# A change to a kernel

A Trainium2 kernel in Tile. Each change is traced through the code before it is run; then its result is given, and at the end why.

## The inputs

The reference program's inputs, by name, type and shape:

~~~text
x: float32 [3125, 256]
src: int32 [53125]
dst: int32 [53125]
edge_type_16: int32 [53125]
edge_weight: float32 [53125]
L0_gnn_thetas: float32 [3, 256, 256]
L0_gnn_phis: float32 [3, 256, 256]
L0_gnn_gammas: float32 [3, 256]
L0_gnn_betas: float32 [3, 256]
L1_gnn_basis1: float32 [8, 256, 256]
L1_gnn_att1: float32 [16, 8]
L1_gnn_root1: float32 [256, 256]
L1_gnn_bias1: float32 [256]
L1_gnn_ln1_g: float32 [256]
L1_gnn_ln1_b: float32 [256]
L1_gnn_basis2: float32 [8, 256, 256]
L1_gnn_att2: float32 [16, 8]
L1_gnn_root2: float32 [256, 256]
L1_gnn_bias2: float32 [256]
L1_gnn_ln2_g: float32 [256]
L1_gnn_ln2_b: float32 [256]
L2_gnn_W: float32 [256, 256]
L2_gnn_b: float32 [256]
L3_gnn_Wqkv: float32 [256, 768]
L3_gnn_bqkv: float32 [768]
L3_gnn_ln_attn_g: float32 [256]
L3_gnn_ln_attn_b: float32 [256]
L3_gnn_ln_res_g: float32 [256]
L3_gnn_ln_res_b: float32 [256]
L3_gnn_W_in: float32 [256, 1024]
L3_gnn_b_in: float32 [1024]
L3_gnn_W_out: float32 [1024, 256]
L3_gnn_b_out: float32 [256]
~~~

## The kernel

This version passes the check below. Parts that the changes do not touch are left out, as marked.

~~~python
from contextlib import ExitStack
import numpy as np
import concourse.bass as bass
import concourse.tile as tile
from concourse import mybir
from concourse._compat import with_exitstack
F32 = mybir.dt.float32
BF = mybir.dt.bfloat16
I32 = mybir.dt.int32
AF = mybir.ActivationFunctionType
OP = mybir.AluOpType
AX = mybir.AxisListType
PSUM = bass.MemoryType.PSUM
DRAM = bass.MemoryType.DRAM
N = 3125
E = 53125
D = 256
T = 25
KS = [42, 24, 22, 21, 20, 20, 19, 18, 18, 17, 17, 17, 16, 16, 15, 15, 14, 14, 14, 13, 13, 12, 11, 10, 9]
NRS = [128] * 24 + [53]
SO = [sum(KS[:j]) for j in range(T)]
# ... lines 22 to 25 left out
KP = [k + 1 for k in KS]
# ... lines 27 to 41 left out
    if (KP[_j], NRS[_j]) not in MOFF:
# ... lines 43 to 48 left out
        kp, o, w = KP[j], MOFF[(KP[j], NRS[j])], WID[j]
# ... lines 50 to 58 left out
def bc(t, free, off=0, parts=None):
    a = t if isinstance(t, bass.AP) else t[:]
    p = list(a.ap[0])
    if parts is not None:
        p = [p[0], parts]
    return bass.AP(tensor=a.tensor, offset=a.offset + off, ap=[p] + [list(f) for f in free])
class Kern:
    def __init__(self, tc, ins, out, stop=None):
        self.tc, self.nc, self.i, self.out, self.stop = tc, tc.nc, ins, out, stop
        self.done = False
    def gather(self, out, table, idx, axis=0):
        self.nc.gpsimd.indirect_dma_start(
            out=out, out_offset=None, in_=table,
            in_offset=bass.IndirectOffsetOnAxis(ap=idx, axis=axis))
# ... lines 73 to 81 left out
        self.pos = self.cst.tile([128, S], I32, name="pos_nm")
        self.mask = self.cst.tile([128, S], F32, name="mask_nm")
# ... lines 84 to 91 left out
        self.x1t = self.dr.tile([T * 128, 256], F32, name="x1t")
        self.h1t = self.dr.tile([T * 128, 256], F32, name="h1t")
        self.yt = self.dr.tile([T * 128, 256], F32, name="yt")
        self.qvt = self.dr.tile([T * 128, 512], F32, name="qvt")
        self.kt = self.dr.tile([T * 128, 256], F32, name="kt")
        self.fl = [self.dr.tile([3, 128 * KP[j]], F32, name=f"fl{j}") for j in range(T)]
        self.xpc = ExitStack()
        xpp = self.xpc.enter_context(tc.tile_pool(name="xpp", bufs=1, side="right"))
        self.xp = [xpp.tile([128, D], F32, name=f"xp{j}") for j in range(T)]
# ... lines 101 to 125 left out
        with tc.tile_pool(name="fin", bufs=1) as fp, tc.tile_pool(name="finp", bufs=1, space=PSUM) as fpp:
# ... lines 127 to 135 left out
    def dump(self, tiles, key):
        if self.stop != key:
            return False
        for j in range(T):
            nr = NRS[j]
            self.scatter(tiles[j][:nr], j)
        self.done = True
        return True
    def scatter(self, src, j):
        nr = NRS[j]
        self.nc.gpsimd.indirect_dma_start(
            out=self.out, out_offset=bass.IndirectOffsetOnAxis(ap=self.nperm[:nr, j:j + 1], axis=0),
            in_=src, in_offset=None)
# ... lines 149 to 152 left out
        self.ident = cst.tile([128, 128], F32, name="ident")
# ... lines 154 to 162 left out
        self.ones = cst.tile([128, 128], F32, name="ones")
# ... lines 164 to 169 left out
        self.iop = cst.tile([128, 1], F32, name="iop")
        nc.gpsimd.iota(self.iop, pattern=[[0, 1]], base=0, channel_multiplier=1,
                       allow_small_or_imprecise_dtypes=True)
# ... lines 173 to 180 left out
        wp = ctx.enter_context(tc.tile_pool(name="w0", bufs=1))
        self.w0 = [wp.tile([128, 2, 512], F32, name=f"w0_{l}") for l in range(3)]
# ... lines 183 to 187 left out
        with tc.tile_pool(name="w0l", bufs=2) as lp, tc.tile_pool(name="w0p", bufs=2, space=PSUM) as pp:
# ... lines 189 to 200 left out
    def pre(self, ctx):
        nc, tc = self.nc, self.tc
        p = ctx.enter_context(tc.tile_pool(name="pre", bufs=1))
        pp = ctx.enter_context(tc.tile_pool(name="prep", bufs=2, space=PSUM))
# ... lines 205 to 234 left out
        zt = p.tile([1, PADF * 3], F32, name="zt")
# ... lines 236 to 242 left out
            tp = p2.tile([128, 2, 128], F32, name="tp")
# ... lines 244 to 256 left out
            pq = p2.tile([128, 256], F32, name="pq")
# ... lines 258 to 269 left out
        ep = pp.tile([128, T], F32, name="ep", tag="sm")
        nc.tensor.matmul(ep, self.uincl, cnt, start=True, stop=False)
        nc.tensor.matmul(ep, self.ones, cum, start=False, stop=True)
# ... lines 273 to 287 left out
        nc.vector.tensor_tensor(oh, bc(pay, [[5, T], [0, 64]], off=2), bc(self.iocb, [[0, T], [1, 64]]), OP.is_equal)
# ... lines 289 to 298 left out
        bp = pp.tile([128, 64], F32, name="bp", tag="sm")
        nc.tensor.matmul(bp, self.ustr, rr, start=True, stop=False)
        nc.tensor.matmul(bp, tb, self.ltstr, start=False, stop=True)
# ... lines 302 to 335 left out
        nc.vector.tensor_copy(self.key, ip_s[:, 2])
        t0 = self.tabs[0]
# ... lines 338 to 353 stand in the diff
            nc.vector.scalar_tensor_tensor(kc, self.key, 3.0, self.kcb, OP.mult, OP.add)
            nc.vector.tensor_scalar(f[:, T:2 * T], kc, float(3 * PADF), None, OP.is_gt)
            with tc.tile_pool(name="chk", bufs=1) as cp:
# ... lines 357 to 387 left out
                ps = tp_.tile([128, 2, 128], F32, name="tp")
# ... lines 389 to 392 left out
        def fetch(j):
            K, nr = KS[j], NRS[j]
            blk = bp.tile([128, KS[0] + 1, 3], F32, name="blk")
            tot = (2 * PADF + E) * 3
            w = (K + 1) * 3
            view = self.etab[0:tot // w * w].rearrange("(a b) -> a b", b=w)
            self.gather(blk[:nr, :K + 1].rearrange("p a b -> p (a b)"), view, self.idxb[:nr, j:j + 1], axis=1)
            m = self.mask[:nr, SO[j]:SO[j] + K]
            nc.vector.tensor_scalar(m, self.ioc[:nr, :K], self.key[:nr, j:j + 1], float(K + 1), OP.add, OP.is_ge)
            d = bp.tile([128, KS[0]], F32, name="dsel")
# ... lines 403 to 431 stand in the diff
                et = ep.tile([16, 1024], F32, name="et16")
# ... lines 433 to 447 stand in the diff
            if l == 0:
                fetch(0)
# ... lines 450 to 473 stand in the diff
                        nc.vector.tensor_tensor(acc[:nr, :g], prev[:nr, :g, :256], t[:nr, :g, :256], OP.max)
                        if g < 4:
# ... lines 476 to 504 stand in the diff
            sc = st.tile([128, 2, 2], F32, name=f"sc{l}")
            ve = st.tile([128, 2], F32, name=f"ve{l}")
# ... lines 507 to 510 left out
            nc.vector.tensor_tensor(ve, mv[:, :, 0], sc[:, 0], OP.mult)
            nc.vector.tensor_tensor(sc[:, 1], self.bet[:, l], ve, OP.subtract)
            for c0 in range(0, N, 512):
# ... lines 514 to 551 stand in the diff
        mv = pool.tile([128, 2], F32, name="ln_mv", bufs=4)
        rs = pool.tile([128, 1], F32, name="ln_rs", bufs=4)
        nc.vector.bn_stats(st[:nr], u)
# ... lines 555 to 560 stand in the diff
        nc = self.nc
# ... lines 562 to 568 stand in the diff
        return t
    def L1(self, ctx):
        nc, tc = self.nc, self.tc
        wp = ctx.enter_context(tc.tile_pool(name="l1w", bufs=1))
        em = wp.tile([128, MTOT], F32, name="emask")
        nc.scalar.dma_start(em, self.i["emask"])
        basis, root, bias, lg, lb = [], [], [], [], []
        for li in (1, 2):
# ... lines 577 to 589 left out
        w2 = wp.tile([128, 2, 256], F32, name="w2")
        nc.scalar.dma_start(w2, self.i["L2_gnn_W"].rearrange("(k p) o -> p k o", p=128))
        rc = wp.tile([128, T], F32, name="rc")
        nc.vector.tensor_scalar(rc, self.key, 1.0, None, OP.add)
        self.dinv = self.cst.tile([128, T], F32, name="dinv")
# ... lines 595 to 605 stand in the diff
                K, kp, nr, nch, wd = KS[j], KP[j], NRS[j], NCH[j], WID[j]
                mv = wk.tile([128, mvw], F32, name="mv")
                o = MOFF[(kp, nr)]
                nc.vector.tensor_tensor(
                    mv[:, :nch * wd * 8].rearrange("p (c w b) -> p c w b", c=nch, w=wd),
                    bc(em, [[wd, nch], [1, wd], [0, 8]], off=o),
                    bc(self.coef, [[16, nch], [0, wd], [1, 8]], off=CO[j] * 16 + li * 8), OP.mult)
                halves = [(0, min(nr, 64))] + ([(64, nr)] if nr > 64 else [])
                zt = [zp_.tile([128, 2, 512], F32, name="z") for _ in halves]
# ... lines 615 to 624 stand in the diff
                    n0, n1 = WIN[j][c]
                    for q, (a, b) in enumerate(halves):
# ... lines 627 to 629 left out
                        for h in range(2):
                            off = (c * wd + s0 - n0) * 8
                            nc.tensor.matmul(zt[q][:, h, (s0 - a) * 8:(s1 - a) * 8], g[:, h * 128:(h + 1) * 128],
                                             mv[:, off:off + (s1 - s0) * 8],
# ... lines 634 to 674 stand in the diff
        wq = wp.tile([128, 2, 768], F32, name="wq")
        nc.scalar.dma_start(wq, self.i["L3_gnn_Wqkv"].rearrange("(k p) o -> p k o", p=128))
        bq = wp.tile([1, 768], F32, name="bq")
        nc.scalar.dma_start(bq, self.i["L3_gnn_bqkv"].rearrange("(a b) -> a b", a=1))
        b2 = self.bcl(wp, "b2", self.i["L2_gnn_b"])
        ag = self.bcl(wp, "ag", self.i["L3_gnn_ln_attn_g"])
        ab = self.bcl(wp, "ab", self.i["L3_gnn_ln_attn_b"])
# ... lines 682 to 687 left out
        bi = wp.tile([128, 8], F32, name="bi")
        with nc.allow_non_contiguous_dma(reason="small"):
# ... lines 690 to 702 stand in the diff
                    g = gp.tile([128, 4, 256], F32, name="g2")
                    for k in range(min(4, K - k0)):
# ... lines 705 to 799 stand in the diff
        NT = 25
        big = ctx.enter_context(tc.tile_pool(name="sb", bufs=1))
# ... lines 802 to 809 left out
        xs = big.tile([P, NT, 256], F32, name="s_x")
        nc.sync.dma_start(xs, self.i["x"].rearrange("(t p) d -> p t d", p=P))
        dr = ctx.enter_context(tc.tile_pool(name="sdr", bufs=1, space=DRAM))
        tab = dr.tile([N, 256], F32, name="s_tab")
        htab = dr.tile([N, 4096], F32, name="s_h")
        qvt = dr.tile([N, 768], F32, name="s_qkv")
        scd = dr.tile([E, 8], F32, name="s_sc")
        mtd = dr.tile([N, 8], F32, name="s_m")
        ps2 = ctx.enter_context(tc.tile_pool(name="sps", bufs=2, space=PSUM))
        sm = ctx.enter_context(tc.tile_pool(name="ssm", bufs=2))
        dinv = big.tile([P, NT], F32, name="s_dinv")
# ... lines 821 to 826 left out
        def segsum(acc, width, build):
            with tc.tile_pool(name="sgg", bufs=2) as g, tc.tile_pool(name="sg1", bufs=1) as g1:
# ... lines 829 to 844 left out
        with tc.tile_pool(name="sl0", bufs=1) as b0:
            with ExitStack() as c1:
# ... lines 847 to 853 left out
                for l in range(3):
# ... lines 855 to 887 left out
                    for k in range(2):
                        nc.scalar.activation(hT[:, k], aT[:, k], AF.Relu, bias=sc[:, 1, k:k + 1], scale=sc[:, 0, k:k + 1])
            for t in range(NT):
                tp = ps2.tile([128, 2, 128], F32, name="s_tp")
# ... lines 892 to 898 stand in the diff
        with tc.tile_pool(name="sl1", bufs=1) as b1:
            nc.vector.tensor_copy(hs, xs)
            for li in (1, 2):
                with tc.tile_pool(name="sl1w", bufs=1) as bw, tc.tile_pool(name="sl1k", bufs=1) as bk:
# ... lines 903 to 927 left out
                with tc.tile_pool(name="sl1p", bufs=1) as bw, tc.tile_pool(name="sl1q", bufs=2) as bk:
# ... lines 929 to 937 left out
                    for t in range(NT):
# ... lines 939 to 945 left out
                        nc.vector.tensor_tensor(o15, o15, acc[:, t, :256], OP.add)
                        nc.vector.tensor_scalar(o15, o15, cnt[:, t:t + 1], None, OP.mult)
# ... lines 948 to 960 stand in the diff
            w2 = bw.tile([128, 2, 256], F32, name="s_w2")
            nc.sync.dma_start(w2, self.i["L2_gnn_W"].rearrange("(k p) o -> p k o", p=128))
# ... lines 963 to 972 left out
            for t in range(NT):
                u = bk.tile([P, 256], F32, name="s_u")
# ... lines 975 to 981 stand in the diff
            bq = self.bcl(bw, "s_bq", self.i["L3_gnn_bqkv"])
            ag = self.bcl(bw, "s_ag", self.i["L3_gnn_ln_attn_g"])
# ... lines 984 to 990 stand in the diff
                trn(h, ht)
                qk = bk.tile([P, 768], F32, name="s_qk")
# ... lines 993 to 1011 left out
            with tc.tile_pool(name="s_m1", bufs=1) as mp:
# ... lines 1013 to 1045 left out
        with tc.tile_pool(name="sl4", bufs=1) as bw, tc.tile_pool(name="sl4k", bufs=2) as bk:
# ... lines 1047 to 1056 left out
            for t in range(NT):
                rs = bk.tile([P, 8], F32, name="s_rs")
                nc.vector.tensor_scalar(rs, acc[:, t, 256:], 1e-30, None, OP.max)
                nc.vector.reciprocal(rs, rs)
                xx = bk.tile([P, 256], F32, name="s_xx")
                nc.vector.tensor_tensor(xx.rearrange("p (h d) -> p h d", d=32), acc[:, t, :256].rearrange("p (h d) -> p h d", d=32),
# ... lines 1063 to 1069 stand in the diff
                nc.vector.tensor_tensor(xx, xx, bo[:P], OP.add)
                yt = bk.tile([128, 2, P], F32, name="s_yt")
                trn(y, yt)
                gt = bk.tile([128, 8, P], F32, name="s_gt")
                for f in range(8):
                    ps = ps2.tile([128, 512], F32, name="s_ps")
                    for k in range(2):
                        nc.tensor.matmul(ps[:, :P], win[:, k, f * 128:(f + 1) * 128], yt[:, k], start=(k == 0), stop=(k == 1))
                    nc.scalar.activation(gt[:, f], ps[:, :P], AF.Gelu, bias=bi[:, f:f + 1])
                ps = ps2.tile([128, 512], F32, name="s_ps")
# ... lines 1080 to 1086 stand in the diff
_INS = ['x', 'src', 'dst', 'edge_type_16', 'edge_weight', 'L0_gnn_thetas', 'L0_gnn_phis', 'L0_gnn_gammas',
        'L0_gnn_betas', 'L1_gnn_basis1', 'L1_gnn_att1', 'L1_gnn_root1', 'L1_gnn_bias1', 'L1_gnn_ln1_g', 'L1_gnn_ln1_b',
# ... lines 1089 to 1105 left out
~~~

## The check

Each version is built for the chip and then run in the instruction-level simulator with its race detector on. The run must end, and the outputs must be finite and agree with the reference within bounds. A version can fail by a data race, a semaphore race, a deadlock, NaN or inf, wrong values, a read of memory that it has not written, or a refusal by the build. The simulator fills memory that was never written with NaN and refuses most reads of bytes that still belong to an earlier tile. Tile gives a tile its slot at its first write; tiles of one tag take their slots in the order in which the code first writes them, while other ready work may be reordered; a deadlock over slots is found when the kernel is built.

## Change 1, to the kernel above

~~~diff
--- before.py
+++ after.py
@@ -338,16 +338,36 @@
         nc.sync.dma_start(t0[:1536].rearrange("(c p) d -> p c d", p=128), pt[:, :12])
         nc.scalar.dma_start(t0[1536:3072].rearrange("(c p) d -> p c d", p=128), pt[:, 12:24])
         nc.scalar.dma_start(t0[3072:3125], pt[:53, 24])
+    def spawn(self, gen):
+        self.pend.append(gen)
+    def tick(self, n=1):
+        for _ in range(n):
+            for g in list(self.pend):
+                try:
+                    next(g)
+                except StopIteration:
+                    self.pend.remove(g)
+    def drain(self):
+        while self.pend:
+            self.tick()
     def L0(self, ctx):
         nc, tc = self.nc, self.tc
         bp = ctx.enter_context(tc.tile_pool(name="l0b", bufs=3))
-        gp = ctx.enter_context(tc.tile_pool(name="l0g", bufs=12))
+        gp = ctx.enter_context(tc.tile_pool(name="l0g", bufs=9))
         wk = ctx.enter_context(tc.tile_pool(name="l0w", bufs=2))
         st = ctx.enter_context(tc.tile_pool(name="l0s", bufs=1))
         pq_ = ctx.enter_context(tc.tile_pool(name="l0pq", bufs=2, space=PSUM))
         tp_ = ctx.enter_context(tc.tile_pool(name="l0tp", bufs=2, space=PSUM))
         pp_ = ctx.enter_context(tc.tile_pool(name="l0pp", bufs=3, space=PSUM))
-        blks, sels = {}, {}
+        ep = ctx.enter_context(tc.tile_pool(name="emp", bufs=2))
+        eps_ = ctx.enter_context(tc.tile_pool(name="emps", bufs=1, space=PSUM))
+        self.pend = []
+        blks, sels, fls = {}, {}, {}
+        att = st.tile([16, 16], F32, name="att")
+        nc.scalar.dma_start(att[:, :8], self.i["L1_gnn_att1"])
+        nc.scalar.dma_start(att[:, 8:], self.i["L1_gnn_att2"])
+        is15 = st.tile([16, 1], F32, name="is15")
+        nc.vector.tensor_scalar(is15, self.iop[:16], 15.0, None, OP.is_equal)
         def checks():
             f = self.flg
             kc = st.tile([128, T], F32, name="kc")
@@ -403,29 +423,38 @@
             sel = bp.tile([128, KS[0]], I32, name="sel")
             nc.vector.scalar_tensor_tensor(d[:nr, :K], blk[:nr, :K, 0], self.nf[:nr, j:j + 1], m, OP.subtract, OP.mult)
             nc.vector.tensor_scalar(sel[:nr, :K], d[:nr, :K], self.nf[:nr, j:j + 1], None, OP.add)
+            blks[j], sels[j] = blk, sel
+        def fetch2(j):
+            K, nr, blk = KS[j], NRS[j], blks[j]
             nc.vector.tensor_tensor(self.flg[:nr, j:j + 1], blk[:nr, K:K + 1, 0], self.nf[:nr, j:j + 1], OP.not_equal)
-            blks[j], sels[j] = blk, sel
+            fl = bp.tile([128, 3, KP[0]], F32, name="fl")
+            if nr < 128:
+                nc.vector.memset(fl, 0.0)
+            nc.vector.tensor_scalar(fl[:nr, 0, K:K + 1], self.iop[:nr], float(128 * j), None, OP.add)
+            nc.vector.tensor_copy(fl[:nr, 1, :K + 1], blk[:nr, :K + 1, 1])
+            nc.vector.tensor_tensor(fl[:nr, 2, :K], blk[:nr, :K, 2], self.mask[:nr, SO[j]:SO[j] + K], OP.mult)
+            nc.vector.tensor_copy(fl[:nr, 2, K:K + 1], blk[:nr, K:K + 1, 2])
+            fls[j] = fl
         def fetch_x(j):
             nr = NRS[j]
             self.gather(self.xp[j][:nr], self.i["x"], self.nperm[:nr, j:j + 1])
+            yield
+            yield
             tp = tp_.tile([128, 2, 128], F32, name="tp")
             for k in range(2):
                 nc.tensor.transpose(tp[:, k, :nr], self.xp[j][:nr, k * 128:(k + 1) * 128], self.ident[:nr, :nr])
+            yield
             nc.scalar.copy(self.xT[:, :, j * 128:j * 128 + nr], tp[:, :, :nr])
-        ep = ctx.enter_context(tc.tile_pool(name="emp", bufs=2))
-        eps_ = ctx.enter_context(tc.tile_pool(name="emps", bufs=1, space=PSUM))
-        att = st.tile([16, 16], F32, name="att")
-        nc.scalar.dma_start(att[:, :8], self.i["L1_gnn_att1"])
-        nc.scalar.dma_start(att[:, 8:], self.i["L1_gnn_att2"])
-        is15 = st.tile([16, 1], F32, name="is15")
-        nc.vector.tensor_scalar(is15, self.iop[:16], 15.0, None, OP.is_equal)
         def emprep(j):
             kp, nch, nr = KP[j], NCH[j], NRS[j]
             fl = self.fl[j]
             ema = ep.tile([KP[0], 128], F32, name="ema")
             nc.sync.dma_start(ema[:nch], fl[0:1, :nch * 128].rearrange("o (c e) -> (o c) e", e=128))
+            yield
+            yield
             ps = eps_.tile([128, 512], F32, name="emps")
             nc.tensor.transpose(ps[:, :nch], ema[:nch], self.ident[:nch, :nch])
+            yield
             nc.vector.tensor_copy(self.emi[:, CO[j]:CO[j] + nch], ps[:, :nch])
             for c0 in range(0, nch, 8):
                 g = min(8, nch - c0)
@@ -433,15 +462,47 @@
                 ew = ep.tile([16, 1024], F32, name="ew16")
                 nc.sync.dma_start(et[:, :g * 128], fl[1, c0 * 128:(c0 + g) * 128].partition_broadcast(16))
                 nc.sync.dma_start(ew[:, :g * 128], fl[2, c0 * 128:(c0 + g) * 128].partition_broadcast(16))
+                yield
                 nc.vector.scalar_tensor_tensor(et[:, :g * 128], et[:, :g * 128], self.iop[:16], ew[:, :g * 128], OP.is_equal, OP.mult)
                 q0 = (-(c0 * 128) + kp - 1) % kp
                 m = (g * 128 - q0 + kp - 1) // kp
                 v = bc(et, [[kp, m]], off=q0)
                 nc.vector.tensor_scalar(v, v, is15, None, OP.add)
+                yield
                 ps = eps_.tile([128, 512], F32, name="emps")
                 for c in range(g):
                     nc.tensor.matmul(ps[:, c * 16:c * 16 + 16], et[:, c * 128:c * 128 + 128], att, start=True, stop=True)
                 nc.scalar.copy(self.coef[:, CO[j] + c0:CO[j] + c0 + g].rearrange("p c b -> p (c b)"), ps[:, :g * 16])
+        def epil(l, j, acc, stat):
+            K, nr = KS[j], NRS[j]
+            pq = pq_.tile([128, 512], F32, name="pq")
+            for k in range(2):
+                nc.tensor.matmul(pq[:nr], self.xT[:, k, j * 128:j * 128 + nr], self.w0[l][:, k, :], start=(k == 0), stop=(k == 1))
+            nc.vector.tensor_tensor(acc[:nr, 0:2], acc[:nr, 0:2], acc[:nr, 2:4], OP.max)
+            nc.vector.tensor_tensor(acc[:nr, 0], acc[:nr, 0], acc[:nr, 1], OP.max)
+            yield
+            nc.vector.tensor_tensor(acc[:nr, 0], acc[:nr, 0], pq[:nr, :256], OP.max)
+            nc.vector.tensor_tensor(acc[:nr, 1], acc[:nr, 0], pq[:nr, 256:], OP.add)
+            yield
+            tp = tp_.tile([128, 2, 128], F32, name="tp")
+            for k in range(2):
+                nc.tensor.transpose(tp[:, k, :nr], acc[:nr, 1, k * 128:(k + 1) * 128], self.ident[:nr, :nr])
+            nc.scalar.activation(self.xT[:, :, j * 128:j * 128 + nr], tp[:, :, :nr], AF.Relu)
+            yield
+            for k in range(2):
+                nc.vector.bn_stats(stat[:, k, j], self.xT[:, k, j * 128:j * 128 + nr])
+        def x1gen(j):
+            nr = NRS[j]
+            tp = tp_.tile([128, 2, 128], F32, name="tp")
+            for k in range(2):
+                nc.tensor.transpose(tp[:nr, k, :], self.xT[:, k, j * 128:j * 128 + nr], self.ident)
+            yield
+            u = wk.tile([128, 256], F32, name="ptl", bufs=4)
+            nc.vector.tensor_tensor(u[:nr], tp[:nr].rearrange("p a b -> p (a b)"), self.xp[j][:nr], OP.add)
+            yield from self.ln(wk, u[:nr], self.xp[j][:nr], nr)
+            nc.sync.dma_start(self.x1t[j * 128:j * 128 + nr], self.xp[j][:nr])
+            yield
+            yield from self.tr(tp_, self.xp[j], self.xT[:, :, j * 128:j * 128 + nr], nr)
         for l in range(3):
             stat = st.tile([128, 2, T, 6], F32, name=f"stat{l}")
             rl = 257 if l == 0 else 256
@@ -450,24 +511,23 @@
                 fetch(1)
             for j in range(T):
                 K, nr = KS[j], NRS[j]
-                acc = wk.tile([128, 4, 256], F32, name="acc")
-                chunks = [(k, min(4, K - k)) for k in range(0, K, 4)]
+                if l == 0:
+                    if j + 2 < T:
+                        fetch(j + 2)
+                    self.spawn(fetch_x(j))
+                    fetch2(j)
+                if l == 1:
+                    self.spawn(emprep(j))
+                acc = wk.tile([128, 4, 256], F32, name="acc", bufs=3)
                 prev = None
-                if l == 0:
-                    fl = bp.tile([128, 3, KP[0]], F32, name="fl")
-                    if nr < 128:
-                        nc.vector.memset(fl, 0.0)
-                    nc.vector.tensor_scalar(fl[:nr, 0, K:K + 1], self.iop[:nr], float(128 * j), None, OP.add)
-                    nc.vector.tensor_copy(fl[:nr, 1, :K + 1], blks[j][:nr, :K + 1, 1])
-                    nc.vector.tensor_tensor(fl[:nr, 2, :K], blks[j][:nr, :K, 2], self.mask[:nr, SO[j]:SO[j] + K], OP.mult)
-                    nc.vector.tensor_copy(fl[:nr, 2, K:K + 1], blks[j][:nr, K:K + 1, 2])
-                for ci, (k0, g) in enumerate(chunks):
+                for ci, k0 in enumerate(range(0, K, 4)):
+                    g = min(4, K - k0)
                     t = gp.tile([128, 4, 257], F32, name="g")
                     for k in range(g):
                         idx = sels[j][:nr, k0 + k:k0 + k + 1] if l == 0 else self.pos[:nr, SO[j] + k0 + k:SO[j] + k0 + k + 1]
                         self.gather(t[:nr, k, :rl], self.tabs[l][:N], idx)
                     if l == 0:
-                        nc.scalar.copy(fl[:nr, 0, k0:k0 + g], t[:nr, :g, 256])
+                        nc.scalar.copy(fls[j][:nr, 0, k0:k0 + g], t[:nr, :g, 256])
                     if ci == 0:
                         prev = t
                     elif ci == 1:
@@ -476,29 +536,14 @@
                             nc.vector.tensor_copy(acc[:nr, g:], prev[:nr, g:, :256])
                     else:
                         nc.vector.tensor_tensor(acc[:nr, :g], acc[:nr, :g], t[:nr, :g, :256], OP.max)
+                    self.tick()
                 if l == 0:
-                    nc.vector.tensor_copy(self.pos[:nr, SO[j]:SO[j] + K], fl[:nr, 0, :K])
-                    nc.sync.dma_start(self.fl[j].rearrange("d (p k) -> p d k", p=128), fl[:, :, :K + 1])
-                    fetch_x(j)
-                    if j + 2 < T:
-                        fetch(j + 2)
-                pq = pq_.tile([128, 512], F32, name="pq")
-                for k in range(2):
-                    nc.tensor.matmul(pq[:nr], self.xT[:, k, j * 128:j * 128 + nr], self.w0[l][:, k, :], start=(k == 0), stop=(k == 1))
-                nc.vector.tensor_tensor(acc[:nr, 0:2], acc[:nr, 0:2], acc[:nr, 2:4], OP.max)
-                nc.vector.tensor_tensor(acc[:nr, 0], acc[:nr, 0], acc[:nr, 1], OP.max)
-                nc.vector.tensor_tensor(acc[:nr, 0], acc[:nr, 0], pq[:nr, :256], OP.max)
-                nc.vector.tensor_tensor(acc[:nr, 1], acc[:nr, 0], pq[:nr, 256:], OP.add)
-                tp = tp_.tile([128, 2, 128], F32, name="tp")
-                for k in range(2):
-                    nc.tensor.transpose(tp[:, k, :nr], acc[:nr, 1, k * 128:(k + 1) * 128], self.ident[:nr, :nr])
-                nc.scalar.activation(self.xT[:, :, j * 128:j * 128 + nr], tp[:, :, :nr], AF.Relu)
-                for k in range(2):
-                    nc.vector.bn_stats(stat[:, k, j], self.xT[:, k, j * 128:j * 128 + nr])
-                if l == 1:
-                    emprep(j)
-                if l == 0 and j == 3:
-                    checks()
+                    nc.vector.tensor_copy(self.pos[:nr, SO[j]:SO[j] + K], fls[j][:nr, 0, :K])
+                    nc.sync.dma_start(self.fl[j].rearrange("d (p k) -> p d k", p=128), fls[j][:, :, :K + 1])
+                    if j == 3:
+                        checks()
+                self.spawn(epil(l, j, acc, stat))
+            self.drain()
             mv = st.tile([128, 2, 2], F32, name=f"mv{l}")
             for k in range(2):
                 nc.vector.bn_aggr(mv[:, k], stat[:, k].rearrange("p a b -> p (a b)"))
@@ -514,38 +559,20 @@
                 c1 = min(c0 + 512, N)
                 for k in range(2):
                     nc.scalar.activation(self.xT[:, k, c0:c1], self.xT[:, k, c0:c1], AF.Relu, bias=sc[:, 1, k:k + 1], scale=sc[:, 0, k:k + 1])
-                if l < 2:
-                    for j in range(c0 // 128, (c1 + 127) // 128):
-                        nr = NRS[j]
+                for j in range(c0 // 128, (c1 + 127) // 128):
+                    nr = NRS[j]
+                    if l < 2:
                         pq = pp_.tile([128, 256], F32, name="pp")
                         for k in range(2):
                             nc.tensor.matmul(pq[:nr], self.xT[:, k, j * 128:j * 128 + nr], self.w0[l + 1][:, k, :256], start=(k == 0), stop=(k == 1))
                         ptl = wk.tile([128, 256], F32, name="ptl", bufs=4)
                         nc.vector.tensor_copy(ptl[:nr], pq[:nr])
                         nc.sync.dma_start(self.tabs[l + 1][j * 128:j * 128 + nr], ptl[:nr])
-            if l == 2 and self.stop != "h02":
-                for j in range(T):
-                    nr = NRS[j]
-                    tp = tp_.tile([128, 2, 128], F32, name="tp")
-                    for k in range(2):
-                        nc.tensor.transpose(tp[:nr, k, :], self.xT[:, k, j * 128:j * 128 + nr], self.ident)
-                    u = wk.tile([128, 256], F32, name="ptl", bufs=4)
-                    nc.vector.tensor_tensor(u[:nr], tp[:nr].rearrange("p a b -> p (a b)"), self.xp[j][:nr], OP.add)
-                    self.ln(wk, u[:nr], self.xp[j][:nr], nr)
-                    nc.sync.dma_start(self.x1t[j * 128:j * 128 + nr], self.xp[j][:nr])
-                    self.tr(tp_, self.xp[j], self.xT[:, :, j * 128:j * 128 + nr], nr)
-                self.dump(self.xp, "x1")
-            if self.stop == f"h0{l}":
-                for j in range(T):
-                    nr = NRS[j]
-                    tp = tp_.tile([128, 2, 128], F32, name="tp")
-                    for k in range(2):
-                        nc.tensor.transpose(tp[:nr, k, :], self.xT[:, k, j * 128:j * 128 + nr], self.ident)
-                    o = wk.tile([128, 256], F32, name="ptl", bufs=4)
-                    nc.vector.tensor_copy(o[:nr], tp[:nr].rearrange("p a b -> p (a b)"))
-                    self.scatter(o[:nr], j)
-                self.done = True
-                return
+                    else:
+                        self.spawn(x1gen(j))
+                        self.tick()
+            self.drain()
+        self.dump(self.xp, "x1")
     def ln(self, pool, u, out, nr):
         nc = self.nc
         st = pool.tile([128, 6], F32, name="ln_st", bufs=4)
@@ -555,6 +582,7 @@
         nc.vector.bn_aggr(mv[:nr], st[:nr])
         nc.vector.tensor_scalar(rs[:nr], mv[:nr, 1:2], EPS, None, OP.add)
         nc.scalar.activation(rs[:nr], rs[:nr], AF.Sqrt)
+        yield
         nc.vector.reciprocal(rs[:nr], rs[:nr])
         nc.vector.tensor_scalar(out, u, mv[:nr, 0:1], rs[:nr], OP.subtract, OP.mult)
     def tr(self, psp, src, dst, nr, name="tp"):
@@ -562,7 +590,11 @@
         tp = psp.tile([128, 2, 128], F32, name=name)
         for k in range(2):
             nc.tensor.transpose(tp[:, k, :nr], src[:nr, k * 128:(k + 1) * 128], self.ident[:nr, :nr])
+        yield
         nc.scalar.copy(dst, tp[:, :, :nr])
+    def lnf(self, *a):
+        for _ in self.ln(*a):
+            pass
     def bcl(self, pool, name, ap):
         t = pool.tile([128, ap.shape[0]], F32, name=name)
         self.nc.scalar.dma_start(t, ap.partition_broadcast(128))
@@ -595,11 +627,53 @@
         nc.scalar.activation(self.dinv, rc, AF.Sqrt)
         nc.vector.reciprocal(self.dinv, self.dinv)
         nc.vector.reciprocal(rc, rc)
-        gp = ctx.enter_context(tc.tile_pool(name="l1g", bufs=20))
+        gp = ctx.enter_context(tc.tile_pool(name="l1g", bufs=24))
         wk = ctx.enter_context(tc.tile_pool(name="l1k", bufs=2))
         zp_ = ctx.enter_context(tc.tile_pool(name="l1z", bufs=2, space=PSUM))
         yp_ = ctx.enter_context(tc.tile_pool(name="l1y", bufs=1, space=PSUM))
         mvw = max(NCH[j] * WID[j] * 8 for j in range(T))
+        def epil(li, j, zt, zs, halves):
+            nr = NRS[j]
+            q = len(halves) - 1
+            self.evac(zs, zt, halves, q)
+            y2 = yp_.tile([128, 256], F32, name="y2")
+            for h in range(2):
+                nc.tensor.matmul(y2[:nr], self.xT[:, h, j * 128:j * 128 + nr], root[li][:, h], start=(h == 0), stop=False)
+            nc.tensor.matmul(y2[:nr], self.ones[0:1, :nr], bias[li], start=False, stop=True)
+            yield
+            yp = yp_.tile([128, 256], F32, name="yp")
+            for b in range(8):
+                for h in range(2):
+                    nc.tensor.matmul(yp[:nr], zs[:, h, b, :nr], basis[li][:, b, h, :], start=(b + h == 0), stop=(b + h == 8))
+                if b == 3:
+                    yield
+            yield
+            t = wk.tile([128, 256], F32, name="t")
+            nc.scalar.activation(t[:nr], yp[:nr], AF.Copy, scale=rc[:nr, j:j + 1])
+            u = wk.tile([128, 256], F32, name="u")
+            nc.vector.tensor_tensor(u[:nr], t[:nr], y2[:nr], OP.add)
+            yield from self.ln(wk, u[:nr], t[:nr], nr)
+            nc.vector.tensor_tensor(t[:nr], t[:nr], lg[li][:nr], OP.mult)
+            nc.vector.tensor_tensor(t[:nr], t[:nr], lb[li][:nr], OP.add)
+            if li == 0:
+                hh = wk.tile([128, 256], F32, name="hh")
+                nc.scalar.activation(hh[:nr], t[:nr], AF.Relu)
+                nc.sync.dma_start(self.h1t[j * 128:j * 128 + nr], hh[:nr])
+                yield
+                yield from self.tr(yp_, hh, self.xT[:, :, j * 128:j * 128 + nr], nr)
+            else:
+                nc.vector.scalar_tensor_tensor(u[:nr], t[:nr], 0.0, self.xp[j][:nr], OP.max, OP.add)
+                yield from self.ln(wk, u[:nr], self.xp[j][:nr], nr)
+                yield
+                xt = wk.tile([128, 2, 128], F32, name="xt")
+                yield from self.tr(yp_, self.xp[j], xt[:, :, :nr], nr)
+                yw = yp_.tile([128, 256], F32, name="yw")
+                for h in range(2):
+                    nc.tensor.matmul(yw[:nr], xt[:, h, :nr], w2[:, h], start=(h == 0), stop=(h == 1))
+                yield
+                hh = wk.tile([128, 256], F32, name="hh")
+                nc.scalar.activation(hh[:nr], yw[:nr], AF.Copy, scale=self.dinv[:nr, j:j + 1])
+                nc.sync.dma_start(self.yt[j * 128:j * 128 + nr], hh[:nr])
         for li in range(2):
             table = (self.x1t, self.h1t)[li]
             for j in range(T):
@@ -615,10 +689,6 @@
                 first = [True, True]
                 zs = wk.tile([128, 2, 8, 128], F32, name="zs")
                 done = 0
-                def evac(q):
-                    a, b = halves[q]
-                    for h in range(2):
-                        nc.scalar.copy(zs[:, h, :, a:b], bc(zt[q], [[1, 8], [8, b - a]], off=h * 512))
                 for c in range(nch):
                     g = gp.tile([128, 256], F32, name="gx")
                     self.gather(g, table[:N], self.emi[:, CO[j] + c:CO[j] + c + 1])
@@ -634,41 +704,17 @@
                                              start=first[q], stop=True, skip_group_check=True)
                         first[q] = False
                     if done == 0 and len(halves) == 2 and n1 >= 64 and (c + 1 == nch or WIN[j][c + 1][0] >= 64):
-                        evac(0)
+                        self.evac(zs, zt, halves, 0)
                         done = 1
-                evac(len(halves) - 1)
-                yp = yp_.tile([128, 256], F32, name="yp")
-                for b in range(8):
-                    for h in range(2):
-                        nc.tensor.matmul(yp[:nr], zs[:, h, b, :nr], basis[li][:, b, h, :], start=(b + h == 0), stop=(b + h == 8))
-                y2 = yp_.tile([128, 256], F32, name="y2")
-                for h in range(2):
-                    nc.tensor.matmul(y2[:nr], self.xT[:, h, j * 128:j * 128 + nr], root[li][:, h], start=(h == 0), stop=False)
-                nc.tensor.matmul(y2[:nr], self.ones[0:1, :nr], bias[li], start=False, stop=True)
-                t = wk.tile([128, 256], F32, name="t")
-                nc.scalar.activation(t[:nr], yp[:nr], AF.Copy, scale=rc[:nr, j:j + 1])
-                u = wk.tile([128, 256], F32, name="u")
-                nc.vector.tensor_tensor(u[:nr], t[:nr], y2[:nr], OP.add)
-                self.ln(wk, u[:nr], t[:nr], nr)
-                nc.vector.tensor_tensor(t[:nr], t[:nr], lg[li][:nr], OP.mult)
-                nc.vector.tensor_tensor(t[:nr], t[:nr], lb[li][:nr], OP.add)
-                if li == 0:
-                    hh = wk.tile([128, 256], F32, name="hh")
-                    nc.scalar.activation(hh[:nr], t[:nr], AF.Relu)
-                    nc.sync.dma_start(self.h1t[j * 128:j * 128 + nr], hh[:nr])
-                    self.tr(yp_, hh, self.xT[:, :, j * 128:j * 128 + nr], nr)
-                else:
-                    nc.vector.scalar_tensor_tensor(u[:nr], t[:nr], 0.0, self.xp[j][:nr], OP.max, OP.add)
-                    self.ln(wk, u[:nr], self.xp[j][:nr], nr)
-                    xt = wk.tile([128, 2, 128], F32, name="xt")
-                    self.tr(yp_, self.xp[j], xt[:, :, :nr], nr)
-                    yw = yp_.tile([128, 256], F32, name="yp")
-                    for h in range(2):
-                        nc.tensor.matmul(yw[:nr], xt[:, h, :nr], w2[:, h], start=(h == 0), stop=(h == 1))
-                    hh = wk.tile([128, 256], F32, name="hh")
-                    nc.scalar.activation(hh[:nr], yw[:nr], AF.Copy, scale=self.dinv[:nr, j:j + 1])
-                    nc.sync.dma_start(self.yt[j * 128:j * 128 + nr], hh[:nr])
+                    if c % 2 == 1 or kp < 16:
+                        self.tick()
+                self.spawn(epil(li, j, zt, zs, halves))
+            self.drain()
         self.dump(self.xp, "x2")
+    def evac(self, zs, zt, halves, q):
+        a, b = halves[q]
+        for h in range(2):
+            self.nc.scalar.copy(zs[:, h, :, a:b], bc(zt[q], [[1, 8], [8, b - a]], off=h * 512))
     def L23(self, ctx):
         nc, tc = self.nc, self.tc
         wp = ctx.enter_context(tc.tile_pool(name="l3w", bufs=1))
@@ -690,13 +736,39 @@
             nc.scalar.dma_start(bi, self.i["L3_gnn_b_in"].rearrange("(k p) -> p k", p=128))
         bo = wp.tile([1, 256], F32, name="bo")
         nc.scalar.dma_start(bo, self.i["L3_gnn_b_out"].rearrange("(a b) -> a b", a=1))
+        self.pend = []
         with ExitStack() as c1:
             gp = c1.enter_context(tc.tile_pool(name="l2g", bufs=10))
             wk = c1.enter_context(tc.tile_pool(name="l2k", bufs=3))
             pp = c1.enter_context(tc.tile_pool(name="l2p", bufs=2, space=PSUM))
+            def epil2(j, acc):
+                nr = NRS[j]
+                u = wk.tile([128, 256], F32, name="u")
+                nc.vector.scalar_tensor_tensor(u[:nr], acc[:nr], self.dinv[:nr, j:j + 1], b2[:nr], OP.mult, OP.add)
+                nc.vector.scalar_tensor_tensor(u[:nr], u[:nr], 0.0, self.xp[j][:nr], OP.max, OP.add)
+                yield from self.ln(wk, u[:nr], self.xp[j][:nr], nr)
+                h = wk.tile([128, 256], F32, name="h")
+                yield from self.ln(wk, self.xp[j][:nr], h[:nr], nr)
+                nc.vector.tensor_tensor(h[:nr], h[:nr], ag[:nr], OP.mult)
+                nc.vector.tensor_tensor(h[:nr], h[:nr], ab[:nr], OP.add)
+                yield
+                ht = wk.tile([128, 2, 128], F32, name="ht")
+                yield from self.tr(pp, h, ht[:, :, :nr], nr)
+                qp = pp.tile([128, 768], F32, name="qp")
+                for a, b in ((0, 512), (512, 768)):
+                    for k in range(2):
+                        nc.tensor.matmul(qp[:nr, a:b], ht[:, k, :nr], wq[:, k, a:b], start=(k == 0), stop=False)
+                    nc.tensor.matmul(qp[:nr, a:b], self.ones[0:1, :nr], bq[:, a:b], start=False, stop=True)
+                yield
+                qs = wk.tile([128, 768], F32, name="qs")
+                nc.scalar.activation(qs[:nr, :256], qp[:nr, :256], AF.Copy, scale=1.0 / 16.0)
+                nc.scalar.copy(qs[:nr, 256:512], qp[:nr, 512:])
+                nc.scalar.copy(qs[:nr, 512:], qp[:nr, 256:512])
+                nc.sync.dma_start(self.qvt[j * 128:j * 128 + nr], qs[:nr, :512])
+                nc.sync.dma_start(self.kt[j * 128:j * 128 + nr], qs[:nr, 512:])
             for j in range(T):
                 K, nr = KS[j], NRS[j]
-                acc = wk.tile([128, 256], F32, name="acc")
+                acc = wk.tile([128, 256], F32, name="acc", bufs=4)
                 nc.sync.dma_start(acc[:nr], self.yt[j * 128:j * 128 + nr])
                 nc.vector.tensor_scalar(acc[:nr], acc[:nr], 2.0, None, OP.mult)
                 for k0 in range(0, K, 4):
@@ -705,95 +777,94 @@
                         s = SO[j] + k0 + k
                         self.gather(g[:nr, k], self.yt[:N], self.pos[:nr, s:s + 1])
                         nc.vector.scalar_tensor_tensor(acc[:nr], g[:nr, k], self.mask[:nr, s:s + 1], acc[:nr], OP.mult, OP.add)
-                u = wk.tile([128, 256], F32, name="u")
-                nc.vector.scalar_tensor_tensor(u[:nr], acc[:nr], self.dinv[:nr, j:j + 1], b2[:nr], OP.mult, OP.add)
-                nc.vector.scalar_tensor_tensor(u[:nr], u[:nr], 0.0, self.xp[j][:nr], OP.max, OP.add)
-                self.ln(wk, u[:nr], self.xp[j][:nr], nr)
-                h = wk.tile([128, 256], F32, name="h")
-                self.ln(wk, self.xp[j][:nr], h[:nr], nr)
-                nc.vector.tensor_tensor(h[:nr], h[:nr], ag[:nr], OP.mult)
-                nc.vector.tensor_tensor(h[:nr], h[:nr], ab[:nr], OP.add)
-                ht = wk.tile([128, 2, 128], F32, name="ht")
-                self.tr(pp, h, ht[:, :, :nr], nr)
-                qp = pp.tile([128, 768], F32, name="qp")
-                for a, b in ((0, 512), (512, 768)):
-                    for k in range(2):
-                        nc.tensor.matmul(qp[:nr, a:b], ht[:, k, :nr], wq[:, k, a:b], start=(k == 0), stop=False)
-                    nc.tensor.matmul(qp[:nr, a:b], self.ones[0:1, :nr], bq[:, a:b], start=False, stop=True)
-                qs = wk.tile([128, 768], F32, name="qs")
-                nc.scalar.activation(qs[:nr, :256], qp[:nr, :256], AF.Copy, scale=1.0 / 16.0)
-                nc.scalar.copy(qs[:nr, 256:512], qp[:nr, 512:])
-                nc.scalar.copy(qs[:nr, 512:], qp[:nr, 256:512])
-                nc.sync.dma_start(self.qvt[j * 128:j * 128 + nr], qs[:nr, :512])
-                nc.sync.dma_start(self.kt[j * 128:j * 128 + nr], qs[:nr, 512:])
+                    self.tick()
+                self.spawn(epil2(j, acc))
+            self.drain()
             if self.dump(self.xp, "x3"):
                 return
         gp = ctx.enter_context(tc.tile_pool(name="l3g", bufs=12))
         wk = ctx.enter_context(tc.tile_pool(name="l3k", bufs=2))
         pp = ctx.enter_context(tc.tile_pool(name="l3p", bufs=1, space=PSUM))
-        for j in range(T):
+        def score(own, vw, st, k0, gn, sc, nr):
+            pr = wk.tile([128, 4, 256], F32, name="pr", bufs=3)
+            nc.vector.tensor_tensor(pr[:nr, :gn], bc(vw, [[st, gn], [1, 256]], parts=nr), bc(own, [[0, gn], [1, 256]], off=512, parts=nr), OP.mult)
+            nc.vector.tensor_reduce(sc[:nr, k0:k0 + gn], pr[:nr, :gn].rearrange("p g (h d) -> p g h d", d=32), AX.X, OP.add)
+        def epil3(j, sc, mb, groups):
             K, nr = KS[j], NRS[j]
-            own = wk.tile([128, 768], F32, name="own")
-            nc.sync.dma_start(own[:nr, :512], self.qvt[j * 128:j * 128 + nr])
-            nc.sync.dma_start(own[:nr, 512:], self.kt[j * 128:j * 128 + nr])
-            mb = wk.tile([128, KS[0]], F32, name="mb")
-            nc.vector.tensor_scalar(mb[:nr, :K], self.mask[:nr, SO[j]:SO[j] + K], 1e30, -1e30, OP.mult, OP.add)
-            sc = wk.tile([128, KP[0], 8], F32, name="sc")
-            groups = []
-            for k0 in list(range(0, K, 4)) + [K]:
-                gn = min(4, K - k0) if k0 < K else 1
-                if k0 < K:
-                    g = gp.tile([128, 4, 512], F32, name="g3")
-                    for k in range(gn):
-                        s = SO[j] + k0 + k
-                        self.gather(g[:nr, k], self.qvt[:N], self.pos[:nr, s:s + 1])
-                    vw, st = g, 512
-                else:
-                    vw, st = own, 768
-                groups.append((vw, st, k0, gn))
-                pr = wk.tile([128, 4, 256], F32, name="pr", bufs=3)
-                nc.vector.tensor_tensor(pr[:nr, :gn], bc(vw, [[st, gn], [1, 256]], parts=nr), bc(own, [[0, gn], [1, 256]], off=512, parts=nr), OP.mult)
-                nc.vector.tensor_reduce(sc[:nr, k0:k0 + gn], pr[:nr, :gn].rearrange("p g (h d) -> p g h d", d=32), AX.X, OP.add)
             nc.vector.tensor_tensor(sc[:nr, :K], sc[:nr, :K], bc(mb, [[1, K], [0, 8]], parts=nr), OP.add)
             m = wk.tile([128, 3, 8], F32, name="m")
             nc.vector.tensor_reduce(m[:nr, 0], sc[:nr, :K + 1].rearrange("p k h -> p h k"), AX.X, OP.max)
             nc.vector.tensor_tensor(sc[:nr, :K + 1], sc[:nr, :K + 1], bc(m, [[0, K + 1], [1, 8]], parts=nr), OP.subtract)
             nc.scalar.activation(sc[:nr, :K + 1], sc[:nr, :K + 1], AF.Exp)
+            yield
             nc.vector.tensor_reduce(m[:nr, 1], sc[:nr, :K + 1].rearrange("p k h -> p h k"), AX.X, OP.add)
             nc.vector.reciprocal(m[:nr, 2], m[:nr, 1])
-            ap_ = pp.tile([128, 256], F32, name="ap")
-            for vw, st, k0, gn in groups:
+            ap_ = pp.tile([128, 256], F32, name="ap", bufs=2)
+            for gi, (vw, st, k0, gn) in enumerate(groups):
                 pr = wk.tile([128, 4, 256], F32, name="pr", bufs=3)
                 nc.vector.tensor_tensor(pr[:nr, :gn].rearrange("p g (h d) -> p g h d", d=32),
                                         bc(vw, [[st, gn], [32, 8], [1, 32]], off=256, parts=nr),
                                         bc(sc, [[8, gn], [1, 8], [0, 32]], off=k0 * 8, parts=nr), OP.mult)
                 for k in range(gn):
-                    nc.tensor.matmul(ap_[:nr], self.ident[:nr, :nr], pr[:nr, k], start=(k0 + k == 0), stop=(k0 + k == K))
-            xx = wk.tile([128, 256], F32, name="xx")
+                    nc.tensor.matmul(ap_[:nr], self.ident[:nr, :nr], pr[:nr, k], start=(gi == 0 and k == 0),
+                                     stop=(gi == len(groups) - 1 and k == gn - 1))
+                if gi % 2 == 1:
+                    yield
+            yield
+            xx = wk.tile([128, 256], F32, name="xx", bufs=3)
             nc.vector.tensor_tensor(xx[:nr].rearrange("p (h d) -> p h d", d=32), ap_[:nr].rearrange("p (h d) -> p h d", d=32),
                                     bc(m, [[1, 8], [0, 32]], off=16, parts=nr), OP.mult)
             nc.vector.tensor_tensor(xx[:nr], xx[:nr], self.xp[j][:nr], OP.add)
-            y = wk.tile([128, 256], F32, name="y")
-            self.ln(wk, xx[:nr], y[:nr], nr)
+            y = wk.tile([128, 256], F32, name="y", bufs=3)
+            yield from self.ln(wk, xx[:nr], y[:nr], nr)
             nc.vector.tensor_tensor(y[:nr], y[:nr], rg[:nr], OP.mult)
             nc.vector.tensor_tensor(y[:nr], y[:nr], rb[:nr], OP.add)
             nc.vector.tensor_tensor(xx[:nr], xx[:nr], self.xp[j][:nr], OP.add)
+            yield
             yt = wk.tile([128, 2, 128], F32, name="yt")
-            self.tr(pp, y, yt[:, :, :nr], nr)
+            yield from self.tr(pp, y, yt[:, :, :nr], nr)
             hp = pp.tile([128, 8, 128], F32, name="hp")
             gt = wk.tile([128, 8, 128], F32, name="gt")
             for f in range(8):
                 for k in range(2):
                     nc.tensor.matmul(hp[:, f, :nr], win[:, k, f * 128:(f + 1) * 128], yt[:, k, :nr], start=(k == 0), stop=(k == 1))
+                if f == 3:
+                    yield
+            yield
+            for f in range(8):
                 nc.scalar.activation(gt[:, f, :nr], hp[:, f, :nr], AF.Gelu, bias=bi[:, f:f + 1])
+            yield
             op = pp.tile([128, 256], F32, name="op")
             for f in range(8):
                 nc.tensor.matmul(op[:nr], gt[:, f, :nr], wout[:, f], start=(f == 0), stop=False)
             nc.tensor.matmul(op[:nr], self.ones[0:1, :nr], bo, start=False, stop=True)
+            yield
             nc.vector.tensor_tensor(y[:nr], op[:nr], xx[:nr], OP.add)
             fo = wk.tile([128, 256], F32, name="fo")
-            self.ln(wk, y[:nr], fo[:nr], nr)
+            yield from self.ln(wk, y[:nr], fo[:nr], nr)
+            yield
             self.scatter(fo[:nr], j)
+        for j in range(T):
+            K, nr = KS[j], NRS[j]
+            own = wk.tile([128, 768], F32, name="own", bufs=3)
+            nc.sync.dma_start(own[:nr, :512], self.qvt[j * 128:j * 128 + nr])
+            nc.sync.dma_start(own[:nr, 512:], self.kt[j * 128:j * 128 + nr])
+            mb = wk.tile([128, KS[0]], F32, name="mb", bufs=3)
+            nc.vector.tensor_scalar(mb[:nr, :K], self.mask[:nr, SO[j]:SO[j] + K], 1e30, -1e30, OP.mult, OP.add)
+            sc = wk.tile([128, KP[0], 8], F32, name="sc", bufs=3)
+            groups = [(own, 768, K, 1)]
+            score(own, own, 768, K, 1, sc, nr)
+            for k0 in range(0, K, 4):
+                gn = min(4, K - k0)
+                g = gp.tile([128, 4, 512], F32, name="g3")
+                for k in range(gn):
+                    s = SO[j] + k0 + k
+                    self.gather(g[:nr, k], self.qvt[:N], self.pos[:nr, s:s + 1])
+                groups.append((g, 2048 // 4, k0, gn))
+                score(own, g, 512, k0, gn, sc, nr)
+                self.tick(2 if K > 14 else 3)
+            self.spawn(epil3(j, sc, mb, groups))
+        self.drain()
     def slow(self, ctx):
         nc, tc = self.nc, self.tc
         P, C = EP, EC
@@ -892,7 +963,7 @@
                 for k in range(2):
                     nc.tensor.transpose(tp[:P, k], hT[:, k, t * P:(t + 1) * P], self.ident)
                 nc.vector.tensor_tensor(xs[:, t], xs[:, t], tp[:P].rearrange("p a b -> p (a b)"), OP.add)
-                self.ln(sm, xs[:, t], xs[:, t], P)
+                self.lnf(sm, xs[:, t], xs[:, t], P)
         big2 = ctx.enter_context(tc.tile_pool(name="sb2", bufs=1))
         hs = big2.tile([P, NT, 256], F32, name="s_hs")
         acc = big2.tile([P, NT, 264], F32, name="s_acc")
@@ -948,13 +1019,13 @@
                         nc.vector.tensor_tensor(o15, o15, ps[:P, :256], OP.add)
                         nc.vector.tensor_tensor(o15, o15, bias[:P], OP.add)
                         nc.vector.tensor_tensor(o15, o15, hs[:, t], OP.add)
-                        self.ln(bk, o15, o15, P)
+                        self.lnf(bk, o15, o15, P)
                         nc.vector.tensor_tensor(o15, o15, lg[:P], OP.mult)
                         nc.vector.tensor_tensor(o15, o15, lb[:P], OP.add)
                         nc.vector.tensor_scalar(hs[:, t], o15, 0.0, None, OP.max)
             for t in range(NT):
                 nc.vector.tensor_tensor(xs[:, t], xs[:, t], hs[:, t], OP.add)
-                self.ln(sm, xs[:, t], xs[:, t], P)
+                self.lnf(sm, xs[:, t], xs[:, t], P)
         def gather_tab(g, c, ix, fx, msg):
             self.gather(msg, tab[:], ix[:, 0:1])
         with tc.tile_pool(name="sl2", bufs=1) as bw, tc.tile_pool(name="sl2k", bufs=2) as bk:
@@ -975,7 +1046,7 @@
                 nc.vector.tensor_tensor(u, hs[:, t], acc[:, t, :256], OP.add)
                 nc.vector.scalar_tensor_tensor(u, u, dinv[:, t:t + 1], b2[:P], OP.mult, OP.add)
                 nc.vector.scalar_tensor_tensor(u, u, 0.0, xs[:, t], OP.max, OP.add)
-                self.ln(bk, u, xs[:, t], P)
+                self.lnf(bk, u, xs[:, t], P)
         with tc.tile_pool(name="sl3", bufs=1) as bw, tc.tile_pool(name="sl3k", bufs=2) as bk:
             wq = bw.tile([128, 2, 768], F32, name="s_wq")
             nc.sync.dma_start(wq, self.i["L3_gnn_Wqkv"].rearrange("(k p) o -> p k o", p=128))
@@ -984,7 +1055,7 @@
             ab = self.bcl(bw, "s_ab", self.i["L3_gnn_ln_attn_b"])
             for t in range(NT):
                 h = bk.tile([P, 256], F32, name="s_u")
-                self.ln(bk, xs[:, t], h, P)
+                self.lnf(bk, xs[:, t], h, P)
                 nc.vector.tensor_tensor(h, h, ag[:P], OP.mult)
                 nc.vector.tensor_tensor(h, h, ab[:P], OP.add)
                 ht = bk.tile([128, 2, P], F32, name="s_ht")
@@ -1063,7 +1134,7 @@
                                         bc(rs, [[1, 8], [0, 32]]), OP.mult)
                 nc.vector.tensor_tensor(xx, xx, xs[:, t], OP.add)
                 y = bk.tile([P, 256], F32, name="s_y")
-                self.ln(bk, xx, y, P)
+                self.lnf(bk, xx, y, P)
                 nc.vector.tensor_tensor(y, y, rg[:P], OP.mult)
                 nc.vector.tensor_tensor(y, y, rb[:P], OP.add)
                 nc.vector.tensor_tensor(xx, xx, xs[:, t], OP.add)
@@ -1080,7 +1151,7 @@
                 for f in range(8):
                     nc.tensor.matmul(ps[:P, :256], gt[:, f], wout[:, f], start=(f == 0), stop=(f == 7))
                 nc.vector.tensor_tensor(xx, xx, ps[:P, :256], OP.add)
-                self.ln(bk, xx, y, P)
+                self.lnf(bk, xx, y, P)
                 nc.sync.dma_start(self.out[t * P:(t + 1) * P], y)
 def emit(tc, ins, out, stop=None):
     Kern(tc, ins, out, stop).run()
~~~

### Trace

1. The diff, in order.
   - `spawn`, `tick`, `drain` and the list `self.pend` are added.
   - L0: pool `l0g` goes from 12 to 9 slots, and `acc` from 2 to 3. `emp`/`emps`, `att` and `is15` are only made earlier.
   - L0: `fetch` is split, with `flg` and `fl` going to `fetch2`. `fetch_x`, `emprep`, `epil` and `x1gen` become generators.
   - `ln` and `tr` become generators, and `lnf` runs `ln` to its end.
   - L1: `gx` goes from 20 to 24 slots, the epilogue is a generator, `yw` gets its own PSUM tag, and `evac` is a method.
   - L23: `epil2` and `epil3` are added. `acc`, `own`, `mb`, `sc`, `xx`, `y` and `ap` get more slots, and the own row is scored first.
   - The slow path calls `lnf`.

2. Does `epil(0,j)` read `xT` before `fetch_x(j)` fills it? `fetch_x` needs four advances: gather, nothing, transposes, `nc.scalar.copy(self.xT...`. K=42 gives 11 ticks and K=13 gives 4, both enough inside iteration j. K=12, 11, 10 and 9 give only 3. `tick` walks the list in insertion order, and `fetch_x(j)` was appended before `epil(l, j, ...)`. On the fourth advance the copy is therefore traced first, then the matmul that reads `xT`. At j=24 `drain` does the same. The list order closes it.

3. Blocks in L0. `fetch(j+2)` now stands before `fetch2(j)`, so blk j, j+1 and j+2 are live in 3 slots. Slot j-1 was last read by `fetch2(j-1)`, and sel j-1 by the gathers of j-1. `fl` is filled for j=24 by `memset(fl, 0.0)` before the DMA of all 128 partitions. `checks()` at j=3 now finds flag columns 0 to 3 where 0 to 3 plus two fetched ahead stood. Its middle lines are left out. It already ran before columns 6 to 24 existed, so it cannot be the place that needs every column.

4. L0 slots. `pq` is written at advance 1 of `epil` and read at 2; `tp` is written and read within advance 3. `acc(j)` ends at advance 3, which with 3 ticks per j falls in j+1, and there are 3 slots. `stat` is complete because `self.drain()` precedes `bn_aggr`. PSUM banks: pq 2, tp 2, pp 3, emps 1, in all 8.

5. Can overlapping `emprep` generators close a slot cycle on `emps` (1), `et16` (2), `ew16` (2) and `ema` (2)? For j=0, nch=43 gives six groups and 16 advances against 11 ticks, so generators do overlap. `ema` is loaded at advance 1 and transposed at 3. Every `et` is loaded two advances before its matmul. The lag is constant and the list order fixed, so `et` tiles and their `emps` tiles are first written in the same relative order. `et` number n waits on the matmul of n-2, whose `emps` tile waits only on earlier ones. A transpose tile of `emps` ends with one `tensor_copy` that needs no `et`. Apart from the wait for that `tensor_copy`, which can be traced later and takes as data only its transpose, every wait points backwards, so a cycle is unlikely.

6. `x1gen`: `tp` is taken at advances 1 and 4 and freed at 2 and 5. In one tick the older generators go first, so each of the two slots has its reader traced before its next writer. `drain` precedes the dump and L1, so `x1t` and `xT` are complete.

7. L1 PSUM: z is [128,2,512] fp32, 2 banks in 2 slots, so 4; yp, y2, tp and yw take 1 each, in all 8. Both z slots belong to one j. z(j+1,0) needs `evac(...,0)`, done in the loop. z(j+1,1) needs the second evac, now advance 1 of `epil(j)`; that ACT copy depends on nothing of j+1. For j=24 the single half is evacuated by q=0.

8. L1 overlap: the longest epilogue, li=1, takes 9 advances, and the least number of ticks in a full tile is 8 (kp 16 or 17). `epil(j)` meets `epil(j+1)` only at advance 9 against 1, past its yp, y2 and tp reads. An accumulation in yp may be split by z matmuls, but these are in other banks; per the Trainium skill's PSUM page, clearing reaches only the bank that is written.

9. `epil2`: 6 advances against at least 3 ticks, so two or three overlap. u lives 1 to 2, h 3 to 4, tp 4 to 5, qp 5 to 6. PSUM is (1+2)·2=6 banks. Each fits its slots.

10. `epil3` is the delicate one: g3 (12 slots) is held until the epilogue, and `score` and `epil3` share `pr` in code order. If a g's slot were freed only by an epilogue `pr` traced after that g's own score, the build would deadlock. Groups: 11 at j=0, then 6,6,6, then 5, 4 and 3. j=0 holds g0 to g10; g11 takes the last slot. After its score, `tick(2)` reaches advance 2, which reads own and g0. g12 then needs g0, already traced. Two more ticks read g1 to g4, against one needed. At j=3, g23 needs g11 of j=1, read during j=2's 12 ticks. At G=5 the needed g lies two or three tiles back, all read by advance 5. No cycle.

11. Remaining `epil3` tags: ap (2) is read near advance 6; y and xx have 3 slots and at most two users. hp is written at 9 to 10 and read at 11, with epilogues at least 8 ticks apart. PSUM: ap 2, tp 1, hp 2, op 1, in all 6. start is set at gi=0, k=0 and stop on the last group, matching the own-first order. `sc[:, K]` is written by `score` before the softmax, and the mask touches only `:K`.

12. Space: L0 shrinks. L1 adds 4 KiB and the last phase about 6.5 KiB. For that phase the shown tiles make g3 98304 + l3k 44904 + weights about 31776 + xp 25600 + pos/mask 3416 = 204000 bytes against about 212,800. The rest of `cst` and the weights are partly left out, so the total cannot be closed.

13. Callers of the new generators: the printed `self.ln` calls use `yield from` or `lnf`, and `self.tr` calls use `yield from`. The body of `trn` in the slow path is left out, so it cannot be settled.

14. Forecast: no fault follows from the printed lines. The riskiest new access is g12 reusing g0's slot, closed by `tick(2)`, which traces the read of g0 before g12. SBUF space and the unseen `trn` remain open.

Verdict before the run: it passes the check (chance of passing: 69 in 100).

### Result

The version passed the check.

## Why change 1 passed

A near version deadlocked:

~~~text
DeadlockException: Deadlock detected!
Tile own_21501 (needed by I-21502, InstDMACopy from kernel.py::850) is waiting for a slot of tag 'own' (without tag= or offset=, a tile's tag is its name) of pool 'l3k' (bufs=3); all of that tag's slots are held by own_20954, own_21133, own_21303.
Tile g3_21163 (needed by I-21166, InstDMACopy from kernel.py::70) is waiting for a slot of tag 'g3' (without tag= or offset=, a tile's tag is its name) of pool 'l3g' (bufs=12); all of that tag's slots are held by g3_20963, g3_20979, g3_20995, g3_21011, g3_21027, g3_21043, g3_21059, g3_21075, g3_21091, g3_21107, g3_21123, g3_21142.
[cut]
~~~

From that version to this one:

~~~diff
--- before.py
+++ after.py
@@ -707,5 +707,5 @@
                         self.evac(zs, zt, halves, 0)
                         done = 1
-                    if c % 2 == 1:
+                    if c % 2 == 1 or kp < 16:
                         self.tick()
                 self.spawn(epil(li, j, zt, zs, halves))
@@ -863,5 +863,5 @@
                 groups.append((g, 2048 // 4, k0, gn))
                 score(own, g, 512, k0, gn, sc, nr)
-                self.tick()
+                self.tick(2 if K > 14 else 3)
             self.spawn(epil3(j, sc, mb, groups))
         self.drain()
~~~

The easiest place to break was the `g3` pool. The first tile of `epil3` work takes eleven tiles (K=42), the next tile's first group takes the twelfth slot, and its second group needs the slot of the very first `g3`. That slot is free only after `epil3` reads it in its second advance.

`self.tick(2 if K > 14 else 3)` traces advances 1 and 2 straight after the twelfth group is scored, so this read stands before the next `g3` write.

In the near version `self.tick()` gave only advance 1. The message fits: the twelve holders are eleven of the first tile, `g3_20963` to `g3_21123`, plus `g3_21142`, and `g3_21163` waits. The rule, stated under The check, is that tiles of one tag are first written in code order. `score` for `g3_21163` takes its `pr` before `epil3` takes the `pr` that reads `g3_20963`. The later `pr` waits for the earlier, the earlier for its gather, and the gather for the later `pr`'s read. The message names the slots; the link through `pr` is likely, read from the code. The `own_21501` wait follows, since `own_20954` is read in the same advance.

On a chip. No chip run of this version is shown, and a pass in the simulator leaves that open.

The trace in hindsight. The forecast was right, and step 10 decided it: it found the `pr` order shared by `score` and `epil3`, counted 11 + 1 slots and closed the cycle with `tick(2)`.

Step 9 is false in one count: "two or three overlap". `epil2` has 6 advances and the least is 3 ticks a tile, so at most two overlap; its slots still fit. The advance numbers of step 11 hold for five or six groups only: with the eleven groups of j=0, `ap` is read at advance 9 and `hp` at 14, and with four or three groups at 5 and 10; those slots still fit too.

Step 3 leaned on the left-out lines of `checks`, step 12 on the left-out `cst` and weights, and step 13 on the unseen `trn`. The pass settles the space: the build found room. It also shows `checks` did no harm under the check. Whether the check ran the slow path with `trn` is not printed. Step 8 treats full tiles only; `NCH` of the last tile is left out.

To carry over. When an epilogue becomes a generator that still reads rotating tiles, count how many loop tiles fit before its first reads are traced. Check whether the loop and the epilogue share a tag whose code order puts the loop's next write ahead of that read.
